# A change to a kernel

A Trainium2 kernel in raw Bass. Each change is traced through the code before it is run; then its result is given, and at the end why.

## The inputs

From the reference program:

~~~python
kernel_name = 'mk_adj_preln_d1_adj_r2_3fd27f'
_drawn_inputs = setup_inputs
def setup_inputs(seed: int=0):
    np.random.seed(seed)
    _w = jnp.asarray
    def _rec_inputs():
        import jax
        import jax.numpy as jnp
        _gk = jax.random.key(seed)
        x = -9.29e-06 + 0.01 * jax.random.normal(jax.random.fold_in(_gk, 1), (8192, 128), jnp.float32)
        _a = jax.random.bernoulli(jax.random.fold_in(_gk, 2), 0.000976562, (8192, 8192))
        _af = _a.astype(jnp.float32)
        adj = _af
        return (x, adj)
    x, adj = _rec_inputs()
    def _L0_gnn_setup():
        import jax, jax.numpy as jnp
        import numpy as np
        N = 2048
        IN_C = 128
        OUT_C = 128
        H = 4
        D = OUT_C // H
        C_CURV = 1.0
        EPS = 1e-15
        MAX_TANH_ARG = 1.0 - 1e-05
        NEG_INF = -1e+30
        def logmap0(x, c):
            sqrt_c = jnp.sqrt(c)
            xn = jnp.maximum(jnp.linalg.norm(x, axis=-1, keepdims=True), EPS)
            arg = jnp.minimum(sqrt_c * xn, MAX_TANH_ARG)
            return jnp.arctanh(arg) * x / (sqrt_c * xn)
        def expmap0(v, c):
            sqrt_c = jnp.sqrt(c)
            vn = jnp.maximum(jnp.linalg.norm(v, axis=-1, keepdims=True), EPS)
            return jnp.tanh(sqrt_c * vn) * v / (sqrt_c * vn)
        key = jax.random.key(seed)
        k_x, k_adj, k_w, k_al, k_ar = jax.random.split(key, 5)
        x = 0.01 * jax.random.normal(k_x, (N, IN_C), dtype=jnp.float32)
        adj = (jax.random.uniform(k_adj, (N, N)) < 0.004).astype(jnp.float32)
        lim_w = float(np.sqrt(6.0 / (IN_C + OUT_C)))
        W = jax.random.uniform(k_w, (OUT_C, IN_C), minval=-lim_w, maxval=lim_w, dtype=jnp.float32)
        lim_a = float(np.sqrt(6.0 / (H + D)))
        a_l = jax.random.uniform(k_al, (H, D), minval=-lim_a, maxval=lim_a, dtype=jnp.float32)
        a_r = jax.random.uniform(k_ar, (H, D), minval=-lim_a, maxval=lim_a, dtype=jnp.float32)
        bias = jnp.zeros((OUT_C,), dtype=jnp.float32)
        return {'x': x, 'adj': adj, 'W': W, 'a_l': a_l, 'a_r': a_r, 'bias': bias}
    _L0_gnn_all = _L0_gnn_setup()
    _L0_gnn_in = {k: v for k, v in _L0_gnn_all.items() if k in ('W', 'a_l', 'a_r', 'bias')}
    del _L0_gnn_all
    return {'x': x, 'adj': adj, 'L0_gnn_W': _L0_gnn_in['W'], 'L0_gnn_a_l': _L0_gnn_in['a_l'], 'L0_gnn_a_r': _L0_gnn_in['a_r'], 'L0_gnn_bias': _L0_gnn_in['bias']}
def setup_inputs(seed=0):
    import zlib
    import numpy as np
    out = dict(_drawn_inputs(seed))
    spreads = {'L0_gnn_bias': (0.0, 0.1)}
    factors = {}
    for name, (base, spread) in spreads.items():
        noise = np.random.default_rng([zlib.crc32(name.encode()), seed]).standard_normal(out[name].shape)
        drawn = base * np.exp(spread * noise) if base else spread * noise
        out[name] = jnp.asarray(drawn.astype(out[name].dtype))
    for name, factor in factors.items():
        out[name] = (out[name] * factor).astype(out[name].dtype)
    return out
~~~

## The kernel

This version passes the check below. Parts that the changes do not touch are left out, as marked.

~~~python
from contextlib import ExitStack
import concourse.bass as bass
from concourse import mybir
P = 128
ALU = mybir.AluOpType
ACT = mybir.ActivationFunctionType
AX = mybir.AxisListType.X
F32 = mybir.dt.float32
BF16 = mybir.dt.bfloat16
I32 = mybir.dt.int32
U32 = mybir.dt.uint32
HEADS = 4
BITS = 8
SEG = 64
SLOTS = 24
NEAR = 12
OCT = 8
ROUNDS = SLOTS // 8
# ... lines 19 to 23 left out
NEG = -1e30
class Steps:
    def __init__(self, eng, sem, base=0, apart=False):
        self.eng, self.sem, self.base, self.n, self.apart = eng, sem, base, 0, apart
    def done(self, ins):
        self.n += 1
        ins.then_inc(self.sem, 1)
    def wait(self):
        self.eng.wait_ge(self.sem, self.base + self.n)
        if self.apart:
            self.eng.nop(nofuse=True)
def build(nc, x, adj, W, a_l, a_r, bias, ident_d, packw_d, posrow_d, onesrow_d, selfid_d, headsel_d, colid_d, ltri_d, allones_d, iota_e_d, out):
    N, D = x.shape
    T = N // P
    PAIRS = T // 2
    WORDS = N // BITS
    NCH = N // CHUNK
    BPC = CHUNK // WORDS
    NSEG = WORDS // SEG
    CANDS = NSEG * 8
    HD = D // HEADS
    ROW = D + HEADS
    RW = ROW + HEADS
    PIECE = 16
    NPIECE = T // PIECE
# ... lines 49 to 61 stand in the diff
        def sb(name, shape, dt=F32):
            return ctx.enter_context(nc.sbuf_tensor(name, shape, dt))
        def ps(name, shape, dt=F32):
            return ctx.enter_context(nc.psum_tensor(name, shape, dt))
        def sem(name):
            return ctx.enter_context(nc.semaphore(name))
# ... lines 68 to 70 left out
        onesrow = sb("onesrow", [3, P], BF16)
        selfid = sb("selfid", [P, T])
# ... lines 73 to 79 stand in the diff
        X = sb("X", [P, T, D])
        H = sb("H", [P, T, RW])
        adjbuf = sb("adjbuf", [P, 2, NCH, CHUNK])
        signs = sb("signs", [P, NCH, CHUNK], BF16)
        GG = sb("GG", [P, 2 * NEAR + OVER, ROW])
        G = GG[:, 0:2 * NEAR, :].rearrange("p (b k) r -> p b k r", b=2)
        GV = GG[:, 2 * NEAR:, :]
        mean = sb("mean", [P, T])
        stat = sb("stat", [P, 2, T])
# ... lines 89 to 113 stand in the diff
        rowmax = sb("rowmax", [P, OCT, HEADS])
        den = sb("den", [P, OCT, HEADS])
        kept_o = sb("kept_o", [P, 2, OCT, D])
        kept = kept_o[:, 0, :, :]
# ... lines 118 to 122 left out
        more = sb("more", [P, OCT], BF16)
        moref = sb("moref", [P, OCT])
# ... lines 125 to 127 left out
        far = sb("far", [P, OCT, OVER + HEADS])
        place = sb("place", [P, OCT, P])
        placeT = rT[:, :, :].rearrange("p b n -> p (b n)").rearrange("p (t e) -> p t e", e=P)
        vfar = sb("vfar", [P, OVER + HEADS])
        vinv = sb("vinv", [P, OVER])
# ... lines 133 to 138 stand in the diff
        m12 = sb("m12", [P, 2, OCT, HEADS])
        c12 = sb("c12", [P, 2, OCT, HEADS])
# ... lines 141 to 143 left out
        eo = place
        nrm = sb("nrm", [P, OCT])
        root8 = sb("root8", [P, OCT])
        norm8 = sb("norm8", [P, OCT])
        tanh8 = sb("tanh8", [P, OCT])
# ... lines 149 to 165 stand in the diff
        pen8 = sb("pen8", [P, 8])
        lg8 = sb("lg8", [P, 9, HEADS])
        prob8 = sb("prob8", [P, 9, HEADS])
        newmax = sb("newmax", [P, HEADS])
        oldmax = sb("oldmax", [P, HEADS])
# ... lines 171 to 178 stand in the diff
        x_landed = [sem(f"x_landed{i}") for i in range(NPIECE)]
        w_landed = sem("w_landed")
# ... lines 181 to 200 left out
        scaled = sem("scaled")
        table_stored = sem("table_stored")
# ... lines 203 to 213 stand in the diff
        summed = sem("summed")
        sums_kept = sem("sums_kept")
        more_made = sem("more_made")
        ranked = sem("ranked")
        vl_step = sem("vl_step")
# ... lines 219 to 233 left out
        maxima_ready = sem("maxima_ready")
        scales_ready = sem("scales_ready")
# ... lines 236 to 241 stand in the diff
        tanh_ready = sem("tanh_ready")
        flags_step = sem("flags_step")
# ... lines 244 to 280 left out
        def along(ap, n):
            return ap.unsqueeze(2).broadcast_to([ap.shape[0], ap.shape[1], n])
# ... lines 283 to 286 left out
        MAXROUNDS = N // 8
# ... lines 288 to 291 left out
        def control(eng, t):
# ... lines 293 to 296 left out
            base = eng.value_load(ctl[0:1, bass.ds(t, 1), 2], min_val=0, max_val=T * MAXROUNDS)
# ... lines 298 to 309 left out
        def _(sp):
# ... lines 311 to 321 left out
            for dst, src in ((packw[:, :, :], packw_d), (posrow[:, :], posrow_d), (onesrow[:, :], onesrow_d),
# ... lines 323 to 325 left out
                sp.dma_start(dst, src).then_inc(const_landed, 16)
# ... lines 327 to 333 left out
            with sp.Fori(1, PAIRS) as pair:
                for b in range(2):
                    for c in range(NCH):
                        sp.wait_ge(signed, pair * (2 * NCH) + (b * NCH + c + 1 - 2 * NCH))
                        load_adj(pair * 2 + b, b, c)
            with sp.If(any_flagged(sp) > 0):
                sp.dma_start(colid, colid_d.broadcast_to([P, N])).then_inc(colid_landed, 16)
                with sp.Fori(0, T) as t:
                    flag, rank, _ = control(sp, t)
                    with sp.If(flag > 0):
                        sp.wait_ge(slow_free, rank + 1)
                        sp.dma_start(slow_keys, adj[bass.ds(t * P, P), :]).then_inc(slow_adj, 16)
                        sp.dma_start(slow_own, table[bass.ds(t * P, P), :]).then_inc(slow_adj, 16)
                        sp.dma_start(slow_x, x[bass.ds(t * P, P), :]).then_inc(slow_adj, 16)
                        sp.wait_ge(out_stored, 16 * (T // OCT))
                        sp.wait_ge(slow_out_ready, rank + 1)
                        sp.dma_start(out[bass.ds(t * P, P), :], slow_out).then_inc(slow_stored, 16)
                        sp.wait_ge(slow_stored, rank * 16 + 16)
                        sp.nop(nofuse=True)
            sp.wait_ge(out_stored, 16 * (T // OCT))
        @block.gpsimd
        def _(pool):
            nc.gpsimd.memset(GGflat[:, :], 0.0).then_inc(cleared, 1)
            pool.wait_ge(table_stored, 16 * NPIECE)
            def fetch(buf, index, done):
                for k in range(NEAR):
                    nc.gpsimd.indirect_dma_start(
# ... lines 361 to 376 stand in the diff
                    with pool.If(flag > 0):
                        count = round_count(pool, t, rank)
                        for r in round_loop(pool, count):
                            with pool.If(r < count):
                                pool.wait_ge(round_lists, base + r + 1)
                                pool.nop(nofuse=True)
                                for k in range(8):
                                    nc.gpsimd.indirect_dma_start(
                                        G[:, 0, k, :], None, table,
                                        bass.IndirectOffsetOnAxis(ap=idx8[:, k:k + 1], axis=0),
                                        bounds_check=N - 1, oob_is_err=False).then_inc(round_gathered, 16)
        @block.scalar
        def _(act):
            def sign(t, b, first=False):
                for c in range(NCH):
                    act.wait_ge(adj_landed[b * NCH + c], (t - b) * 8 + 16)
                    if not first:
                        act.wait_ge(packed, t * NCH + (c + 1 - NCH))
                    nc.scalar.activation(signs[:, c, :], adjbuf[:, b, c, :], ACT.Sign, bias=neg_tiny[:, :]) \
                        .then_inc(signed, 1)
            def keep(quad):
                act.wait_ge(h_done, quad + 1)
                for j in range(2):
                    last = nc.scalar.copy(H[:, 4 * quad + 2 * j:4 * quad + 2 * j + 2, :],
                                          po[:, j, 0:2 * RW].rearrange("p (t c) -> p t c", c=RW))
                last.then_inc(h_read, 1)
            act.wait_ge(tiny_set, 1)
            for i in range(NPIECE):
# ... lines 405 to 409 left out
                nc.scalar.activation(squares, centred_piece(i % 2), ACT.Square).then_inc(squared, 1)
                act.wait_ge(relu_ready, i + 1)
                act.wait_ge(sq_read, 2 * i + 1)
                nc.scalar.activation(squares, centred_piece(i % 2), ACT.Square).then_inc(squared, 1)
                for j in range(PIECE // 4):
                    quad = i * (PIECE // 4) + j
                    act.wait_ge(turned, quad + 1)
                    if quad >= 2:
                        act.wait_ge(h_done, quad - 1)
                    nc.scalar.copy(rT[:, quad % 2, :], pt[:, quad % 2, :]).then_inc(rT_ready, 1)
# ... lines 420 to 427 left out
            nc.scalar.activation(sm[:, 2, :], sm[:, 1, :], ACT.Ln, bias=1.0, scale=1.0).then_inc(logs_ready, 1)
            nc.scalar.activation(sm[:, 3, :], sm[:, 1, :], ACT.Ln, bias=1.0, scale=-1.0).then_inc(logs_ready, 1)
            def keep_sums(g, j):
                if j == 0:
                    act.wait_ge(merged, g + 1)
                act.wait_ge(summed, g * OCT + (j + 1 + FREE))
                nc.scalar.copy(kept[:, j, :], po[:, j % 2, 0:D]).then_inc(sums_kept, 1)
# ... lines 435 to 445 stand in the diff
                    act.wait_ge(out_ready, g)
                    act.dma_start(out_t[:, bass.ds((g - 1) * OCT, OCT), :], X[:, bass.ds((g - 1) * OCT, OCT), :]) \
                        .then_inc(out_stored, 16)
            def octet(g, first, last):
                for j in range(OCT):
# ... lines 451 to 465 stand in the diff
                            nc.scalar.copy(placeT[:, 4 * h:4 * h + 4, :].rearrange("p t e -> p (t e)"),
                                           pt[:, 0, :]).then_inc(placeT_ready, 1)
                keep_sums(g, OCT - 1)
# ... lines 469 to 475 stand in the diff
                octet(g, False, False)
            octet(T // OCT - 1, False, True)
            for n in range(len(POLISH)):
                polish(T // OCT, n)
            with act.If(any_flagged(act) > 0):
                with act.Fori(0, T) as t:
                    flag, rank, base = control(act, t)
                    with act.If(flag > 0):
                        count = round_count(act, t, rank)
                        for r in round_loop(act, count):
                            with act.If(r < count):
                                act.wait_ge(round_logits, base + r + 1)
                                nc.scalar.activation(prob8[:, :, :], lg8[:, :, :], ACT.Exp).then_inc(round_probs, 1)
                        act.wait_ge(slow_o, rank + 1)
                        nc.scalar.activation(eo[:, 0, :], o[:, 0, :], ACT.Exp, scale=-1.0).then_inc(slow_expo, 1)
                        act.wait_ge(slow_nrm, rank + 1)
                        nc.scalar.activation(root8[:, 0:1], nrm[:, 0:1], ACT.Sqrt).then_inc(slow_root, 1)
# ... lines 493 to 495 left out
        def _(pe):
            pe.wait_ge(w_landed, 16 * 5)
            nc.tensor.transpose(pt[:, 0, 0:P], wraw[:, :], ident[:, :]).then_inc(w_turned, 1)
# ... lines 499 to 502 left out
            def turn(quad, b, first):
                pe.wait_ge(relu_ready, quad // (PIECE // 4) + 1)
                if not first:
                    pe.wait_ge(rT_ready, quad - 1)
                for j in range(4):
                    tt = (quad % (PIECE // 4)) * 4 + j
                    last = nc.tensor.transpose(pt[:, b, j * P:(j + 1) * P],
                                               centred_piece(quad // (PIECE // 4) % 2)[:, tt, :], ident[:, :])
                last.then_inc(turned, 1)
            def project(quad, b):
# ... lines 513 to 515 left out
                for j in range(4):
                    last = nc.tensor.matmul(po[:, j // 2, (j % 2) * RW:(j % 2 + 1) * RW],
                                            rT[:, b, j * P:(j + 1) * P], waug[:, :], start=True, stop=True)
                last.then_inc(h_done, 1)
            def pack(t, b):
                if not isinstance(t, int) or t >= 2:
                    pe.wait_ge(keys_read, t - 1)
                for half in range(WORDS // 512):
                    nc.tensor.matmul(keys[:, b, half * 512:(half + 1) * 512], onesrow[:, :],
                                     posrow[:, half * 512:(half + 1) * 512], start=True, stop=False)
                for c in range(NCH):
                    pe.wait_ge(signed, t * NCH + (c + 1))
                    for k in range(BPC):
                        for half in range(WORDS // 512):
                            at = k * WORDS + half * 512
                            last = nc.tensor.matmul(keys[:, b, half * 512:(half + 1) * 512],
                                                    packw[:, c * BPC + k, :], signs[:, c, at:at + 512],
                                                    start=False, stop=(c * BPC + k == BITS - 1))
                    last.then_inc(packed, 1)
# ... lines 535 to 544 left out
            def sums(t, b):
                pe.wait_ge(sums_kept, t + (FREE - 1))
                pe.wait_ge(weighted, t + 1)
                for k in range(NEAR):
                    nc.tensor.matmul(po[:, b, 0:D], ident[:, :], G[:, b, k, 0:D], start=(k == 0), stop=False)
                nc.tensor.matmul(po[:, b, 0:D], ident[:, :], selfp[:, b, :], start=False, stop=True) \
# ... lines 551 to 557 stand in the diff
                                     more[:, j:j + 1].broadcast_to([P, OCT - 1 - j]), start=False, stop=False)
# ... lines 559 to 561 left out
                for j in range(OCT):
                    last = nc.tensor.matmul(pt[:, 1, 16:16 + OVER + HEADS], place[:, j, :], far[:, j, :],
                                            start=(j == 0), stop=(j == OCT - 1))
                last.then_inc(far_moved, 1)
                for h in range(2):
                    if h:
                        pe.wait_ge(placeT_ready, g * 2 + 1)
                    for j in range(4):
                        last = nc.tensor.transpose(pt[:, 0, j * P:(j + 1) * P], place[:, 4 * h + j, :], ident[:, :])
                    last.then_inc(place_turned, 1)
            def overflow_sums(g):
                pe.wait_ge(placeT_ready, g * 2 + 2)
                pe.wait_ge(vweighted, g + 1)
                for k in range(OVER):
                    last = nc.tensor.matmul(pt[:, 0, 0:D], ident[:, :], GV[:, k, 0:D], start=(k == 0),
                                            stop=(k == OVER - 1))
                last.then_inc(vsummed, 1)
            def send_back(g):
                pe.wait_ge(vres_ready, g + 1)
                pe.wait_ge(sums_kept, g * OCT + (OCT + FREE))
# ... lines 582 to 584 left out
                for j in range(OCT):
                    last = nc.tensor.matmul(pt[:, j // 4, (j % 4) * D:(j % 4 + 1) * D], placeT[:, j, :], vres[:, 0:D],
                                            start=True, stop=True)
                last.then_inc(sent_back, 1)
            def octet(g, last):
                for j in range(OCT):
# ... lines 591 to 602 stand in the diff
                octet(g, False)
            octet(T // OCT - 1, True)
            pe.wait_ge(main_done, 1)
            nc.tensor.matmul(po[0:1, 0, 0:T], ones[:, :], rowflag[:, :], start=True, stop=True) \
# ... lines 607 to 615 left out
        def _(dve):
# ... lines 617 to 625 left out
            V.tensor_copy(waug[:, 0:D], pt[:, 0, 0:P])
# ... lines 627 to 659 stand in the diff
                                     ALU.logical_shift_right))
                step(V.tensor_copy(wf[:, :, :], wi[:, :, :]))
                for r in range(PEEL):
                    bits = wf[:, :, :].bitcast(I32)
                    dec.done(V.tensor_scalar(topbit[:, :, :], bits, 0x7F800000, None, ALU.bitwise_and))
                    step(V.tensor_scalar(bitno[:, :, :], bits, 23, WORDS.bit_length() - 1,
                                         ALU.logical_shift_right, ALU.logical_shift_left))
# ... lines 667 to 678 stand in the diff
                dec.done(V.tensor_copy(over4[:, :, 3:4], top[:, :, SLOTS - 1:SLOTS]))
# ... lines 680 to 695 stand in the diff
                st.done(V.tensor_reduce(mean[:, here], X[:, here, :], AX, ALU.add))
                st.wait()
                st.done(V.tensor_scalar(mean[:, here], mean[:, here], 1.0 / D, None, ALU.mult))
                st.wait()
# ... lines 700 to 702 left out
                V.tensor_tensor(piece, X[:, here, :], along(mean[:, here], D), ALU.subtract).then_inc(centred, 1)
                dve.wait_ge(squared, 2 * i + 1)
                V.tensor_reduce(stat[:, 0, here], squares, AX, ALU.add).then_inc(sq_read, 1)
                V.tensor_scalar(piece, piece, 0.0, None, ALU.max).then_inc(relu_ready, 1)
                dve.wait_ge(squared, 2 * i + 2)
                V.tensor_reduce(stat[:, 1, here], squares, AX, ALU.add).then_inc(sq_read, 1)
            for i in range(NPIECE):
# ... lines 710 to 717 stand in the diff
            dve.wait_ge(sq_read, 2 * NPIECE)
# ... lines 719 to 741 left out
            small(V.tensor_tensor(lp, lp, rstd, ALU.mult))
            dve.wait_ge(h_read, QUADS)
            for i in range(NPIECE):
# ... lines 745 to 770 stand in the diff
                pr = prob[:, b, :, :]
                rows = G[:, b, :, 0:D].rearrange("p k (h d) -> p k h d", h=HEADS)
                V.tensor_tensor(rows, rows, pr[:, 0:NEAR, :].unsqueeze(3)
                                .broadcast_to([P, NEAR, HEADS, HD]), ALU.mult)
# ... lines 775 to 781 stand in the diff
                    vl.done(ins)
                    vl.wait()
                vl.done(V.tensor_scalar(nomore[:, :], moref[:, :], -1.0, -NEG, ALU.add, ALU.mult))
# ... lines 785 to 790 left out
                for j in range(OCT):
                    last = V.tensor_scalar(place[:, j, :], iota_e[:, :], dest[:, j:j + 1], None, ALU.is_equal)
                last.then_inc(placed, 1)
                dve.wait_ge(far_moved, g + 1)
                step(V.tensor_copy(vfar[:, :], pt[:, 1, 16:16 + OVER + HEADS]))
                step(V.tensor_scalar(vinv[:, :], vfar[:, 0:OVER], 0.5, None, ALU.is_lt))
# ... lines 797 to 802 stand in the diff
                def step(ins):
# ... lines 804 to 815 stand in the diff
                                ALU.subtract).then_inc(vlogits_ready, 1)
                dve.wait_ge(vprobs_ready, g + 1)
                rows = GV[:, :, 0:D].rearrange("p k (h d) -> p k h d", h=HEADS)
# ... lines 819 to 824 left out
                va.wait()
                dve.nop(nofuse=True).then_inc(vres_ready, 1)
                assert va.n == N_VATT, va.n
            def merge(g):
                me = Steps(dve, merge_step, g * N_MERGE)
                def step(ins):
                    me.done(ins)
                    me.wait()
# ... lines 833 to 852 left out
                me.done(V.tensor_tensor(heads(o[:, :, :]), pt[:, :, :].rearrange("p b (c d) -> p (b c) d", d=HD),
                                        along(flat(c2), HD), ALU.mult))
                me.wait()
                V.tensor_tensor(o[:, :, :], o[:, :, :], kept[:, :, :], ALU.add).then_inc(merged, 1)
# ... lines 857 to 863 stand in the diff
                if part == 0:
                    dve.wait_ge(merged, g + 1)
                    V.tensor_tensor(o[:, :, :], o[:, :, :], biasb[:, :].unsqueeze(1).broadcast_to([P, OCT, D]),
# ... lines 867 to 879 stand in the diff
                    po_.done(V.reciprocal(scale8[:, :], norm8[:, :]))
                    po_.wait()
                else:
                    dve.wait_ge(tanh_ready, g)
                    step(V.tensor_tensor(scale8[:, :], scale8[:, :], tanh8[:, :], ALU.mult))
                    step(V.tensor_tensor(o[:, :, :], o[:, :, :], along(scale8[:, :], D), ALU.mult))
                    xs = X[:, bass.ds((g - 1) * OCT, OCT), :]
                    step(V.tensor_tensor(xs, xs, o[:, :, :], ALU.add))
                    dve.nop(nofuse=True).then_inc(out_ready, 1)
                    assert po_.n == N_POL, po_.n
# ... lines 890 to 912 stand in the diff
            octet(T // OCT - 1, False, True)
            for n in range(len(POLISH)):
                polish(T // OCT, n)
            fl = Steps(dve, flags_step)
            def flagstep(ins):
                fl.done(ins)
                fl.wait()
            V.memset(ones[:, :], 1.0)
            V.tensor_scalar(rowflag[:, :], over[:, :], 1.0, None, ALU.is_ge).then_inc(main_done, 1)
# ... lines 922 to 925 left out
            def slow_tile(t, rank, base):
                SLOW, ROUND = 12, 19
                sl = Steps(dve, slow_step, rank * SLOW, apart=True)
                def step(ins):
                    sl.done(ins)
                    sl.wait()
                heads = "p (h d) -> p h d"
                e_l = H[:, bass.ds(t, 1), ROW:RW]
# ... lines 934 to 951 left out
                for r in round_loop(dve, count):
                    with dve.If(r < count):
# ... lines 954 to 967 left out
                        L = lg8[:, 0:8, :]
# ... lines 969 to 1020 left out
            with dve.If(any_flagged(dve) > 0):
# ... lines 1022 to 1025 left out
                with dve.Fori(0, T) as t:
# ... lines 1027 to 1033 left out
                    flag, rank, base = control(dve, t)
                    with dve.If(flag > 0):
                        slow_tile(t, rank, base)
def kernel(x, adj, L0_gnn_W, L0_gnn_a_l, L0_gnn_a_r, L0_gnn_bias):
# ... lines 1038 to 1041 left out
    N = 8192
# ... lines 1043 to 1069 left out
~~~

## The check

Each version is built for the chip and then run in the instruction-level simulator with its race detector on. The run must end, and the outputs must be finite and agree with the reference within bounds. A version can fail by a data race, a semaphore race, a deadlock, NaN or inf, wrong values, a read of memory that it has not written, or a refusal by the build. The simulator fills memory that was never written with NaN and refuses most reads of bytes that still belong to an earlier tile.

## Change 1, to the kernel above

~~~diff
--- before.py
+++ after.py
@@ -49,13 +49,14 @@
     QUADS = T // 4
     EXPO = 127 * WORDS
     ENTRIES = PEEL * SLOTS
-    N_EXT, N_DEC, N_ATT, N_VL, N_VATT, N_MERGE = 2 * ROUNDS, 39, 6, 9, 6, 11
-    N_POL = 10
-    POLISH = (0, 1, 2, 3)
-    POLISH_ACT = (0, 2, 3, 4)
+    N_WORDS, N_DEC, N_ATT, N_VL, N_VATT, N_MERGE = 21, 74, 4, 10, 5, 11
+    N_POL = 6
+    POLISH = (0, 1, 2, 3, 4)
+    POLISH_ACT = (1, 2, 3, 4, 5)
     EARLY = (1, 3)
     VAT = 6
     OVER = SLOTS - NEAR
+    AHEAD = 7
     FREE = 2
     table = nc.dram_tensor("table", (N, ROW), F32, kind="Internal").ap()
     with ExitStack() as ctx:
@@ -73,7 +74,6 @@
         headsel = sb("headsel", [P, HEADS])
         biasb = sb("biasb", [P, D])
         neg_tiny = sb("neg_tiny", [P, 1])
-        wraw = sb("wraw", [P, D])
         acol = sb("acol", [P, 2])
         ablk = sb("ablk", [P, 2 * HEADS])
         waug = sb("waug", [P, RW])
@@ -89,25 +89,27 @@
         root = sb("root", [P, 2, T])
         sm = sb("sm", [P, 8, T])
         rT = sb("rT", [P, 2, 512])
-        cand = sb("cand", [P, CANDS])
-        cand2 = sb("cand2", [P, CANDS])
-        words = sb("words", [P, 2, SLOTS])
-        keyi = sb("keyi", [P, 2, SLOTS], I32)
-        posi = sb("posi", [P, 2, SLOTS], I32)
-        wi = sb("wi", [P, 2, SLOTS], I32)
-        wf = sb("wf", [P, 2, SLOTS])
-        topbit = sb("topbit", [P, 2, SLOTS], I32)
-        bitno = sb("bitno", [P, 2, SLOTS], I32)
-        ents = sb("ents", [P, 2, ENTRIES])
-        notself = sb("notself", [P, 2, ENTRIES])
-        ents2 = sb("ents2", [P, 2, ENTRIES])
-        top = sb("top", [P, 2, SLOTS])
-        topc = sb("topc", [P, 2, SLOTS])
-        inv = sb("inv", [P, 2, SLOTS])
-        idxf = sb("idxf", [P, 2, SLOTS])
-        idx = sb("idx", [P, 2, 2, SLOTS], U32)
-        pen = sb("pen", [P, 2, 2, SLOTS])
-        over4 = sb("over4", [P, 2, 4])
+        cand = sb("cand", [P, 4, CANDS])
+        wraw = cand[:, 0, :]
+        cand2 = sm[:, :, :].rearrange("p (t a) n -> p t (a n)", t=4)
+        words = sb("words", [P, 4, SLOTS])
+        keyi = sb("keyi", [P, 4, SLOTS], I32)
+        posi = sb("posi", [P, 4, SLOTS], I32)
+        wi = sb("wi", [P, 4, SLOTS], I32)
+        wf = sb("wf", [P, 4, SLOTS])
+        topbit = sb("topbit", [P, 4, SLOTS], I32)
+        bitno = sb("bitno", [P, 4, SLOTS], I32)
+        ents = sb("ents", [P, 4, ENTRIES])
+        ents2 = cand2[:, :, 0:ENTRIES]
+        top = sb("top", [P, 4, SLOTS])
+        topc = sb("topc", [P, 4, SLOTS])
+        inv = sb("inv", [P, 4, SLOTS])
+        pen = sb("pen", [P, 4, NEAR])
+        idxf = sb("idxf", [P, 4, NEAR])
+        idx = sb("idx", [P, 2, 4, NEAR], U32)
+        maskel = sb("maskel", [P, 2, 4, NEAR, HEADS])
+        over4 = sb("over4", [P, 4, 4])
+        selfl = sb("selfl", [P, T, HEADS])
         over = sb("over", [P, T])
         lg = sb("lg", [P, 2, NEAR + 1, HEADS])
         prob = sb("prob", [P, 2, NEAR + 1, HEADS])
@@ -133,6 +135,7 @@
         vidxf = sb("vidxf", [P, OVER])
         vidx = sb("vidx", [P, OVER], U32)
         vpen = sb("vpen", [P, OVER])
+        vmaskel = sb("vmaskel", [P, OVER, HEADS])
         vlg = sb("vlg", [P, OVER, HEADS])
         vprob = sb("vprob", [P, OVER, HEADS])
         vres = sb("vres", [P, D + 2 * HEADS])
@@ -149,17 +152,17 @@
         scale8 = sb("scale8", [P, OCT])
         ones = sb("ones", [P, 1])
         rowflag = sb("rowflag", [P, T])
-        flagrow = sb("flagrow", [1, T])
+        spare = cand[0:1, :, :].rearrange("p t n -> p (t n)")
+        flagrow = spare[:, 0:T]
         anyflag = sb("anyflag", [1, 1])
         anyi = sb("anyi", [1, 1], I32)
-        tally = sb("tally", [1, T + 1, 2])
-        ctl = sb("ctl", [1, T, 3], I32)
+        tally = spare[:, T:3 * T + 2].rearrange("p (t c) -> p t c", c=2)
+        ctl = spare[:, 4 * T:7 * T].bitcast(I32).rearrange("p (t c) -> p t c", c=3)
         degree = sb("degree", [P, 1])
         maxdeg = sb("maxdeg", [1, 1])
         degi = sb("degi", [1, 1], I32)
-        rounds = sb("rounds", [1, T], I32)
+        rounds = spare[:, 7 * T:8 * T].bitcast(I32)
         top8 = sb("top8", [P, 8])
-        topc8 = sb("topc8", [P, 8])
         inv8 = sb("inv8", [P, 8])
         idxf8 = sb("idxf8", [P, 8])
         idx8 = sb("idx8", [P, 8], U32)
@@ -171,8 +174,7 @@
         rmax8 = sb("rmax8", [P, HEADS])
         den8 = sb("den8", [P, HEADS])
         sum8 = sb("sum8", [P, HEADS])
-        acc = sb("acc", [P, D])
-        part = sb("part", [P, D])
+        acc, part = kept[:, 2, :], kept[:, 3, :]
         keys = ps("keys", [P, 2, WORDS])
         po = ps("po", [P, 2, 512])
         pt = ps("pt", [P, 2, 512])
@@ -203,11 +205,11 @@
         signed = sem("signed")
         packed = sem("packed")
         keys_read = sem("keys_read")
-        ext_step = sem("ext_step")
         dec_step = sem("dec_step")
         lists_ready = sem("lists_ready")
         gathered = [sem("gathered0"), sem("gathered1")]
         att_step = sem("att_step")
+        dens_made = sem("dens_made")
         logits_ready = sem("logits_ready")
         probs_ready = sem("probs_ready")
         weighted = sem("weighted")
@@ -236,6 +238,9 @@
         merged = sem("merged")
         o_ready = sem("o_ready")
         expo_ready = sem("expo_ready")
+        silu_step = sem("silu_step")
+        silu_ready = sem("silu_ready")
+        o_squared = sem("o_squared")
         norms_ready = sem("norms_ready")
         norms_rooted = sem("norms_rooted")
         norms_kept = sem("norms_kept")
@@ -361,16 +366,16 @@
                         buf[:, k, :], None, table, bass.IndirectOffsetOnAxis(ap=index[:, k:k + 1], axis=0),
                         bounds_check=N - 1, oob_is_err=False).then_inc(done, 16)
             with pool.Fori(0, T // OCT) as g:
-                for i in range(OCT // 2):
-                    if 2 * i == VAT:
+                for i in range(OCT):
+                    if i == VAT:
                         pool.wait_ge(vlists_ready, g + 1)
                         pool.nop(nofuse=True)
                         fetch(GV[:, :, :], vidx[:, :], vgathered)
-                    pool.wait_ge(lists_ready, g * (OCT // 2) + (i + 1))
-                    for b in range(2):
-                        pool.wait_ge(summed, g * OCT + (2 * i + b - 1 + FREE))
-                        pool.nop(nofuse=True)
-                        fetch(G[:, b, :, :], idx[:, i % 2, b, :], gathered[b])
+                    if i % 4 == 0:
+                        pool.wait_ge(lists_ready, g * 2 + (i // 4 + 1))
+                    pool.wait_ge(summed, g * OCT + (i - 1 + FREE))
+                    pool.nop(nofuse=True)
+                    fetch(G[:, i % 2, :, :], idx[:, i // 4, i % 4, :], gathered[i % 2])
             with pool.If(any_flagged(pool) > 0):
                 with pool.Fori(0, T) as t:
                     flag, rank, base = control(pool, t)
@@ -435,11 +440,18 @@
             def polish(g, part):
                 if part == 0:
                     act.wait_ge(o_ready, g)
-                    nc.scalar.activation(eo[:, :, :], o[:, :, :], ACT.Exp, scale=-1.0).then_inc(expo_ready, 1)
+                    nc.scalar.activation(eo[:, :, :], o[:, :, :], ACT.Exp, scale=-1.0).then_inc(silu_step, 1)
+                    act.wait_ge(silu_step, g * 2 - 1)
+                    nc.scalar.activation(eo[:, :, :], eo[:, :, :], ACT.Ln, bias=1.0).then_inc(silu_step, 1)
+                    act.wait_ge(silu_step, g * 2)
+                    nc.scalar.activation(eo[:, :, :], eo[:, :, :], ACT.Exp, scale=-1.0).then_inc(expo_ready, 1)
                 elif part == 1:
+                    act.wait_ge(silu_ready, g)
+                    nc.scalar.activation(eo[:, :, :], o[:, :, :], ACT.Square).then_inc(o_squared, 1)
+                elif part == 2:
                     act.wait_ge(norms_ready, g)
                     nc.scalar.activation(root8[:, :], nrm[:, :], ACT.Sqrt).then_inc(norms_rooted, 1)
-                elif part == 2:
+                elif part == 3:
                     act.wait_ge(norms_kept, g)
                     nc.scalar.activation(tanh8[:, :], norm8[:, :], ACT.Tanh).then_inc(tanh_ready, 1)
                 else:
@@ -451,15 +463,15 @@
                     t = g * OCT + j
                     act.wait_ge(logits_ready, t + 1)
                     nc.scalar.activation(prob[:, j % 2, :, :], lg[:, j % 2, :, :], ACT.Exp).then_inc(probs_ready, 1)
+                    if j:
+                        keep_sums(g, j - 1)
                     if not first and j in POLISH_ACT:
                         polish(g, POLISH_ACT.index(j))
-                    if j:
-                        keep_sums(g, j - 1)
                     if j == VAT:
                         act.wait_ge(vlogits_ready, g + 1)
                         nc.scalar.activation(vprob[:, :, :], vlg[:, :, :], ACT.Exp).then_inc(vprobs_ready, 1)
-                    if not last or j + 5 < OCT:
-                        sign(t + 5, (j + 1) % 2)
+                    if not last:
+                        sign(t + AHEAD + 1, (j + AHEAD + 1) % 2)
                     if j == 3:
                         for h in range(2):
                             act.wait_ge(place_turned, g * 2 + (h + 1))
@@ -469,7 +481,7 @@
                 act.wait_ge(maxima_ready, g + 1)
                 nc.scalar.activation(c12[:, :, :, :], m12[:, :, :, :], ACT.Exp).then_inc(scales_ready, 1)
             act.nop(nofuse=True).then_inc(sums_kept, FREE)
-            for t in range(len(EARLY), 5):
+            for t in range(len(EARLY), AHEAD + 1):
                 sign(t, t % 2)
             octet(0, True, False)
             with act.Fori(1, T // OCT - 1) as g:
@@ -551,7 +563,7 @@
                     .then_inc(summed, 1)
             def overflow_lists(g):
                 pe.wait_ge(merged, g + 1)
-                pe.wait_ge(more_made, g * (OCT // 2) + OCT // 2)
+                pe.wait_ge(more_made, g * 2 + 2)
                 nc.tensor.matmul(pt[:, 1, 0:OCT], ltri[:, :], more[:, :], start=True, stop=False)
                 for j in range(OCT - 1):
                     nc.tensor.matmul(pt[:, 1, j + 1:OCT], allones[:, :],
@@ -591,12 +603,12 @@
                     sums(g * OCT + j, j % 2)
                     if j == VAT:
                         overflow_sums(g)
-                    if not last or j + 5 < OCT:
-                        pack(g * OCT + (j + 5), (j + 1) % 2)
+                    if not last:
+                        pack(g * OCT + (j + AHEAD + 1), (j + AHEAD + 1) % 2)
                     if j == 3:
                         overflow_lists(g)
                 send_back(g)
-            for t in range(len(EARLY), 5):
+            for t in range(len(EARLY), AHEAD + 1):
                 pack(t, t % 2)
             pe.nop(nofuse=True).then_inc(summed, FREE)
             with pe.Fori(0, T // OCT - 1) as g:
@@ -627,33 +639,41 @@
             V.tensor_copy(waug[:, D:RW], pt[:, 1, 0:2 * HEADS]).then_inc(waug_ready, 1)
             dve.wait_ge(cleared, 1)
             def topk(steps, dst, src, spare, imm):
-                for r in range(ROUNDS):
-                    if r:
-                        steps.wait()
-                    dve.nop(nofuse=True)
-                    steps.done(V.max(dst[:, 8 * r:8 * r + 8], src))
-                    if r < ROUNDS - 1:
-                        steps.wait()
-                        dve.nop(nofuse=True)
-                        steps.done(V.match_replace(spare, dst[:, 8 * r:8 * r + 8], src, imm))
+                for phase in range(2 * ROUNDS - 1):
+                    before = steps.base + steps.n
+                    r = phase // 2
+                    for i in range(4):
+                        if phase and i == 0:
+                            dve.wait_ge(steps.sem, before - 1)
+                            dve.nop(nofuse=True)
+                        elif i == (3 if phase else 0):
+                            dve.wait_ge(steps.sem, before)
+                            dve.nop(nofuse=True)
+                        if phase % 2 == 0:
+                            steps.done(V.max(dst[:, i, 8 * r:8 * r + 8], src[:, i, :]))
+                        else:
+                            steps.done(V.match_replace(spare[:, i, :], dst[:, i, 8 * r:8 * r + 8], src[:, i, :], imm))
+                    if phase % 2:
                         src = spare
-            def extract(t, b):
-                ext = Steps(dve, ext_step, t * N_EXT)
+            def extract(t, i, b):
                 dve.wait_ge(packed, t * NCH + NCH)
                 dve.nop(nofuse=True)
                 for s in range(NSEG):
-                    last = V.max(cand[:, 8 * s:8 * s + 8], keys[:, b, s * SEG:(s + 1) * SEG])
+                    last = V.max(cand[:, i, 8 * s:8 * s + 8], keys[:, b, s * SEG:(s + 1) * SEG])
                 last.then_inc(keys_read, 1)
-                dve.wait_ge(keys_read, t + 1)
-                ext.done(V.tensor_reduce(over4[:, b, 0:1], cand[:, 7:CANDS:8], AX, ALU.max))
-                topk(ext, words[:, b, :], cand[:, :], cand2[:, :], -1.0)
-                assert ext.n == N_EXT
-                ext.wait()
-            def decode(pair, q, at):
-                dec = Steps(dve, dec_step, pair * N_DEC)
+            def decode_words(quad):
+                dec = Steps(dve, dec_step, quad * N_DEC)
+                dve.wait_ge(keys_read, quad * 4 + 4)
+                dec.done(V.tensor_reduce(over4[:, :, 0:1], cand[:, :, 7:CANDS:8], AX, ALU.max))
+                topk(dec, words, cand, cand2, -1.0)
+                assert dec.n == N_WORDS, dec.n
+            def decode_lists(quad, q, at):
+                dec = Steps(dve, dec_step, quad * N_DEC)
+                dec.n = N_WORDS
                 def step(ins):
                     dec.done(ins)
                     dec.wait()
+                dec.wait()
                 step(V.tensor_scalar(keyi[:, :, :], words[:, :, :], float(WORDS), None, ALU.mult))
                 dec.done(V.tensor_scalar(posi[:, :, :], keyi[:, :, :], WORDS - 1, None, ALU.bitwise_and))
                 step(V.tensor_scalar(wi[:, :, :], keyi[:, :, :], WORDS.bit_length() - 1, None,
@@ -667,12 +687,11 @@
                     dec.done(V.tensor_tensor(ents[:, :, r * SLOTS:(r + 1) * SLOTS], bitno[:, :, :], posi[:, :, :],
                                              ALU.add))
                     step(V.tensor_tensor(wf[:, :, :], wf[:, :, :], topbit[:, :, :].bitcast(F32), ALU.subtract))
-                own = along(selfid[:, bass.ds(pair * 2, 2)], ENTRIES)
                 step(V.tensor_scalar(ents[:, :, :], ents[:, :, :], 1.0 - EXPO, None, ALU.add))
-                step(V.tensor_tensor(notself[:, :, :], ents[:, :, :], own, ALU.not_equal))
-                step(V.tensor_tensor(ents[:, :, :], ents[:, :, :], notself[:, :, :], ALU.mult))
-                for b in range(2):
-                    topk(dec, top[:, b, :], ents[:, b, :], ents2[:, b, :], -2.0 * EXPO)
+                for i in range(4):
+                    dec.done(V.scalar_tensor_tensor(ents[:, i, :], ents[:, i, :], selfid[:, bass.ds(quad * 4 + i, 1)],
+                                                    ents[:, i, :], ALU.not_equal, ALU.mult))
+                topk(dec, top, ents, ents2, -2.0 * EXPO)
                 dec.done(V.tensor_reduce(over4[:, :, 2:3], wf[:, :, :], AX, ALU.max))
                 dec.done(V.tensor_copy(over4[:, :, 1:2], words[:, :, SLOTS - 1:SLOTS]))
                 dec.wait()
@@ -680,16 +699,22 @@
                 dec.done(V.tensor_scalar(topc[:, :, :], top[:, :, :], 0.0, None, ALU.max))
                 dec.done(V.tensor_scalar(inv[:, :, :], top[:, :, :], 0.5, None, ALU.is_lt))
                 dec.wait()
-                dec.done(V.tensor_reduce(over[:, bass.ds(pair * 2, 2)], over4[:, :, :], AX, ALU.max))
-                dec.done(V.tensor_copy(far[:, at:at + 2, 0:OVER], topc[:, :, NEAR:SLOTS]))
-                dec.done(V.tensor_copy(far[:, at:at + 2, OVER:OVER + HEADS], H[:, bass.ds(pair * 2, 2), ROW:RW]))
-                V.tensor_scalar(moref[:, at:at + 2], top[:, :, NEAR], 0.5, None, ALU.is_gt)
-                V.tensor_scalar(more[:, at:at + 2], top[:, :, NEAR], 0.5, None, ALU.is_gt).then_inc(more_made, 1)
-                dec.done(V.tensor_scalar(pen[:, q, :, :], inv[:, :, :], NEG, None, ALU.mult))
-                step(V.scalar_tensor_tensor(idxf[:, :, :], inv[:, :, :], float(N + 1), topc[:, :, :], ALU.mult,
-                                            ALU.add))
+                dec.done(V.scalar_tensor_tensor(idxf[:, :, :], inv[:, :, 0:NEAR], float(N + 1), topc[:, :, 0:NEAR],
+                                                ALU.mult, ALU.add))
+                step(V.tensor_scalar(pen[:, :, :], inv[:, :, 0:NEAR], NEG, None, ALU.mult))
                 V.tensor_scalar(idx[:, q, :, :], idxf[:, :, :], -1.0, None, ALU.add).then_inc(lists_ready, 1)
-                return dec.n
+                e_l = H[:, bass.ds(quad * 4, 4), ROW:RW]
+                dec.done(V.tensor_copy(maskel[:, q, :, :, :], e_l.unsqueeze(2).broadcast_to([P, 4, NEAR, HEADS])))
+                dec.done(V.tensor_reduce(over[:, bass.ds(quad * 4, 4)], over4[:, :, :], AX, ALU.max))
+                dec.done(V.tensor_copy(far[:, at:at + 4, 0:OVER], topc[:, :, NEAR:SLOTS]))
+                dec.done(V.tensor_copy(far[:, at:at + 4, OVER:OVER + HEADS], e_l))
+                V.tensor_scalar(moref[:, at:at + 4], top[:, :, NEAR], 0.5, None, ALU.is_gt)
+                V.tensor_scalar(more[:, at:at + 4], top[:, :, NEAR], 0.5, None, ALU.is_gt).then_inc(more_made, 1)
+                dec.wait()
+                flatel = maskel[:, q, :, :, :].rearrange("p t k h -> p (t k) h")
+                step(V.tensor_tensor(flatel, flatel, along(pen[:, :, :].rearrange("p t k -> p (t k)"), HEADS),
+                                     ALU.add))
+                assert dec.n == N_DEC, dec.n
             def stats(i):
                 here = slice(i * PIECE, (i + 1) * PIECE)
                 dve.wait_ge(x_landed[i], 16)
@@ -710,8 +735,8 @@
                 stats(i)
             dve.nop(nofuse=True).then_inc(merged, 1)
             dve.wait_ge(const_landed, 16 * 8)
-            extract(0, 0)
-            extract(1, 1)
+            extract(0, 0, 0)
+            extract(1, 1, 1)
             def small(ins):
                 st.done(ins)
                 st.wait()
@@ -745,26 +770,30 @@
                 here = slice(i * PIECE, (i + 1) * PIECE)
                 V.tensor_tensor(H[:, here, :], H[:, here, :], along(lp[:, here], RW), ALU.mult).then_inc(scaled, 1)
             dve.wait_ge(scaled, NPIECE)
-            decode(0, 0, 0)
-            def weigh_logits(g, j, q):
+            small(V.tensor_tensor(selfl[:, :, :], H[:, :, D:ROW], H[:, :, ROW:RW], ALU.add))
+            small(V.scalar_tensor_tensor(selfl[:, :, :], selfl[:, :, :], 0.2, selfl[:, :, :], ALU.mult, ALU.max))
+            extract(2, 2, 0)
+            extract(3, 3, 1)
+            decode_words(0)
+            decode_lists(0, 0, 0)
+            for t in range(4, AHEAD):
+                extract(t, t % 4, t % 2)
+            def weigh_logits(g, j):
                 t, b = g * OCT + j, j % 2
                 att = Steps(dve, att_step, t * N_ATT)
                 def step(ins):
                     att.done(ins)
                     att.wait()
-                own = H[:, bass.ds(t, 1), :]
-                e_l = H[:, bass.ds(t, 1), ROW:RW]
+                L = lg[:, b, :, :]
+                near = L[:, 0:NEAR, :]
+                att.done(V.tensor_copy(L[:, NEAR:NEAR + 1, :], selfl[:, bass.ds(t, 1), :]))
                 dve.wait_ge(gathered[b], (t - b) * (8 * NEAR) + 16 * NEAR)
-                L = lg[:, b, :, :]
-                att.done(V.tensor_tensor(L[:, 0:NEAR, :], G[:, b, :, D:ROW],
-                                         e_l.broadcast_to([P, NEAR, HEADS]), ALU.add))
-                step(V.tensor_tensor(L[:, NEAR:NEAR + 1, :], own[:, :, D:ROW], e_l, ALU.add))
-                Lf = L.rearrange("p k h -> p (k h)")
-                step(V.scalar_tensor_tensor(Lf, Lf, 0.2, Lf, ALU.mult, ALU.max))
-                step(V.tensor_tensor(L[:, 0:NEAR, :], L[:, 0:NEAR, :], along(pen[:, q, b, 0:NEAR], HEADS), ALU.add))
+                step(V.tensor_tensor(near, G[:, b, :, D:ROW], maskel[:, j // 4, j % 4, :, :], ALU.add))
+                step(V.scalar_tensor_tensor(near, near, 0.2, near, ALU.mult, ALU.max))
                 step(V.tensor_reduce(rowmax[:, j, :], L.rearrange("p k h -> p h k"), AX, ALU.max))
                 V.tensor_tensor(L, L, rowmax[:, j:j + 1, :].broadcast_to([P, NEAR + 1, HEADS]),
                                 ALU.subtract).then_inc(logits_ready, 1)
+                assert att.n == N_ATT
             def weigh_rows(g, j):
                 t, b = g * OCT + j, j % 2
                 dve.wait_ge(probs_ready, t + 1)
@@ -775,7 +804,7 @@
                 V.tensor_tensor(selfp[:, b, :].rearrange("p (h d) -> p h d", h=HEADS),
                                 H[:, bass.ds(t, 1), 0:D].rearrange("p u (h d) -> p (u h) d", h=HEADS),
                                 along(pr[:, NEAR, :], HD), ALU.mult).then_inc(weighted, 1)
-                V.tensor_reduce(den[:, j, :], pr.rearrange("p k h -> p h k"), AX, ALU.add).then_inc(att_step, 1)
+                V.tensor_reduce(den[:, j, :], pr.rearrange("p k h -> p h k"), AX, ALU.add).then_inc(dens_made, 1)
             def overflow_lists(g):
                 vl = Steps(dve, vl_step, g * N_VL)
                 def step(ins):
@@ -797,6 +826,9 @@
                 vl.done(V.tensor_scalar(vpen[:, :], vinv[:, :], NEG, None, ALU.mult))
                 step(V.scalar_tensor_tensor(vidxf[:, :], vinv[:, :], float(N + 1), vfar[:, 0:OVER], ALU.mult, ALU.add))
                 V.tensor_scalar(vidx[:, :], vidxf[:, :], -1.0, None, ALU.add).then_inc(vlists_ready, 1)
+                vl.done(V.tensor_tensor(vmaskel[:, :, :], along(vpen[:, :], HEADS),
+                                        vfar[:, OVER:OVER + HEADS].unsqueeze(1).broadcast_to([P, OVER, HEADS]),
+                                        ALU.add))
                 assert vl.n == N_VL, vl.n
             def overflow_weigh(g):
                 va = Steps(dve, vatt_step, g * N_VATT)
@@ -804,12 +836,10 @@
                     va.done(ins)
                     va.wait()
                 dve.wait_ge(vgathered, g * (16 * OVER) + 16 * OVER)
-                step(V.tensor_tensor(vlg[:, :, :], GV[:, :, D:ROW],
-                                     vfar[:, OVER:OVER + HEADS].unsqueeze(1).broadcast_to([P, OVER, HEADS]),
-                                     ALU.add))
+                dve.wait_ge(vl_step, g * N_VL + N_VL)
+                step(V.tensor_tensor(vlg[:, :, :], GV[:, :, D:ROW], vmaskel[:, :, :], ALU.add))
                 Lf = vlg[:, :, :].rearrange("p k h -> p (k h)")
                 step(V.scalar_tensor_tensor(Lf, Lf, 0.2, Lf, ALU.mult, ALU.max))
-                step(V.tensor_tensor(vlg[:, :, :], vlg[:, :, :], along(vpen[:, :], HEADS), ALU.add))
                 vmax = vres[:, D + HEADS:D + 2 * HEADS]
                 step(V.tensor_reduce(vmax, vlg[:, :, :].rearrange("p k h -> p h k"), AX, ALU.max))
                 V.tensor_tensor(vlg[:, :, :], vlg[:, :, :], vmax.unsqueeze(1).broadcast_to([P, OVER, HEADS]),
@@ -857,7 +887,7 @@
                 assert me.n == N_MERGE, me.n
             def polish(g, part):
                 po_ = Steps(dve, pol_step, (g - 1) * N_POL)
-                po_.n = (0, 0, 5, 7)[part]
+                po_.n = (0, 0, 1, 1, 3)[part]
                 def step(ins):
                     po_.done(ins)
                     po_.wait()
@@ -867,13 +897,13 @@
                                     ALU.add).then_inc(o_ready, 1)
                 elif part == 1:
                     dve.wait_ge(expo_ready, g)
-                    step(V.tensor_scalar(eo[:, :, :], eo[:, :, :], 1.0, None, ALU.add))
-                    step(V.reciprocal(eo[:, :, :], eo[:, :, :]))
-                    step(V.tensor_tensor(o[:, :, :], o[:, :, :], eo[:, :, :], ALU.mult))
-                    step(V.tensor_tensor(eo[:, :, :], o[:, :, :], o[:, :, :], ALU.mult))
-                    step(V.tensor_reduce(nrm[:, :], eo[:, :, :], AX, ALU.add))
-                    dve.nop(nofuse=True).then_inc(norms_ready, 1)
+                    po_.done(V.tensor_tensor(o[:, :, :], o[:, :, :], eo[:, :, :], ALU.mult))
+                    po_.wait()
+                    dve.nop(nofuse=True).then_inc(silu_ready, 1)
                 elif part == 2:
+                    dve.wait_ge(o_squared, g)
+                    V.tensor_reduce(nrm[:, :], eo[:, :, :], AX, ALU.add).then_inc(norms_ready, 1)
+                elif part == 3:
                     dve.wait_ge(norms_rooted, g)
                     step(V.tensor_scalar(norm8[:, :], root8[:, :], EPS_NORM, None, ALU.max))
                     dve.nop(nofuse=True).then_inc(norms_kept, 1)
@@ -890,23 +920,22 @@
             def octet(g, first, last):
                 for j in range(OCT):
                     t = g * OCT + j
-                    weigh_logits(g, j, (j // 2) % 2)
+                    weigh_logits(g, j)
+                    if not last or j + AHEAD < OCT:
+                        extract(t + AHEAD, (j + AHEAD) % 4, (j + AHEAD) % 2)
                     weigh_rows(g, j)
                     if j == VAT:
                         overflow_weigh(g)
                     if not first and j in POLISH:
-                        polish(g, j)
-                    if not last or j + 4 < OCT:
-                        extract(t + 4, j % 2)
-                    if j % 2 and (not last or j + 4 < OCT):
-                        decode(g * (OCT // 2) + (j // 2 + 2), (j // 2) % 2, (j + 3) % OCT)
+                        polish(g, POLISH.index(j))
+                    if not last or j < 2:
+                        if j % 4 == 0:
+                            decode_words(g * 2 + (j // 4 + 1))
+                        elif j % 4 == 1:
+                            decode_lists(g * 2 + (j // 4 + 1), (j // 4 + 1) % 2, (j // 4 + 1) % 2 * 4)
                     if j == 3:
                         overflow_lists(g)
                 merge(g)
-            for pair in range(1, 2):
-                extract(2 * pair, 0)
-                extract(2 * pair + 1, 1)
-                decode(pair, pair % 2, 2 * pair)
             octet(0, True, False)
             with dve.Fori(1, T // OCT - 1) as g:
                 octet(g, False, False)
~~~

### Trace

1. The hunks in order.
- Constants: N_WORDS=21, N_DEC=74, N_ATT=4, N_VL=10, N_VATT=5, N_POL=6, five POLISH parts, AHEAD=7.
- Buffers: `cand` becomes [P,4,128]; `wraw`, `flagrow`, `tally`, `ctl` and `rounds` live in it; `cand2` and `ents2` live in `sm`; the lists hold four tiles; `maskel`, `selfl` and `vmaskel` are new; `notself` and `topc8` go; `acc`, `part` move into `kept`.
- Semaphores: `ext_step` goes; `dens_made`, `silu_step`, `silu_ready`, `o_squared` come.
- Pool fetches per tile, with one list wait per four tiles.
- ACT: sigmoid by Exp, Ln, Exp; Square on ACT; signs eight tiles ahead.
- PE: packs eight ahead; `more_made` per quad.
- DVE: interleaved `topk`, extract and decode split, masks folded into e_l, five-part polish, new octet order.

2. Shapes. N=8192 gives T=64, WORDS=1024, NSEG=16, CANDS=128. `sm` is [P,8,64]; "p (t a) n -> p t (a n)" with t=4 gives rows of 2*64=128, which merge contiguously. The old N_DEC is 4+4*PEEL+3+10+3+2+3+2=39, so PEEL=3 and ENTRIES=72, which fits in 128. The `spare` row has 512 words: flagrow 0:64, tally 64:194 (65*2), ctl 256:448, rounds 448:512. No overlap.

3. Step counts. `topk` makes 5 phases of 4, so words are 1+20=21. The lists add 4, 12, 1, 4, 20, 3 (three `over4` writes), 2 (`topc`, `inv`), 2 (`idxf`, `pen`), 4 (`maskel`, `over`, two `far`) and 1: 53, total 74. Attention: copy, add, leaky, reduce = 4. Overflow lists 9+1, overflow attention 6-1. Polish: 1, then `norm8` and reciprocal to 3, then three to 6. The starts (0,0,1,1,3) agree.

4. Do the partial waits in `topk` cover each read? At phase 1, `before` is base+5 for words. Item 0 waits 4, which covers the maxima of items 0 to 2; items 1 and 2 issue under that. Item 3 waits 5, its own maximum. Only DVE increments the semaphore, and its queue is strict FIFO by the Trainium skill's PSUM page. In phase 2, `spare[:, i]` was written one phase before, under the same waits. Phase 0 waits for everything at item 0.

5. Aliases of live data. `wraw` is `cand[:, 0, :]`. PE reads it before DVE copies `waug` from `pt`, and `extract(0, 0, 0)` comes later. `cand2` is first written in `decode_words(0)`, after `dve.wait_ge(scaled, NPIECE)`, which follows the last printed read of `lp`. The two `selfl` steps use `small`, which waits. Next quads: `extract(8)` overwrites `cand[:, 0]` at j=1; its readers are phases 0 and 1 of `decode_words(1)` at j=0, covered by the waits of phase 2.

6. Tiles ahead. Prologue: PE packs 2..7 with `keys_read >= t-1`; pack(7) wants 6, and DVE extracts 0..6. ACT's `sign(7)` wants packed 6, thus keys_read 5, thus `extract(4)`, which follows `decode_lists(0)`; that needs nothing later from ACT. Middle, g=3 j=2 (t=26): DVE extracts 33, packed by PE at t=25; PE packs 34 and waits keys_read 33, which extract(32) gave at t=25. Last: g=6 j=7 packs 63, and g=7 j=0 extracts 63 and decodes quad 15; lists at j=1. Nothing is left over.

7. Quad waits. `decode_words(2g+1)` wants keys_read 8g+8, and the extract of tile 8g+7 came just before. At j=4 it wants 8g+12; tile 8g+11 has been extracted. Pool at i=4 wants lists 2g+2, produced at DVE j=1. `idx[:, 1]` is overwritten at j=1, after DVE waited for the gathers of tiles 8g-4..8g-1; `idx[:, 0]` at j=5, after those of 8g..8g+3. `far[:, 0:4]` is overwritten at j=5, after `far_moved` at j=3. `more_made` is 2g+2 by then.

8. Masks. `maskel[:, q]` is copied, `dec.wait()`, then the penalty is added with a wait. Quad 2g is q=0 and 2g+1 is q=1, which `j // 4` reads. An empty slot gives about -1e30, leaky -2e29, and Exp zero; a real one keeps e_l+0. `bounds_check` leaves finite old rows, first cleared by memset. `vmaskel` is covered by `dve.wait_ge(vl_step, g * N_VL + N_VL)`.

9. `selfid[:, bass.ds(quad * 4 + i, 1)]` is now a [P,1] scalar at a register offset. (ents != own)*ents equals the old pair. All operands are SBUF from partition 0. The Trainium skill does not say whether a register offset is barred for a pointer scalar; this remains a small build risk.

10. `dens_made` has no printed waiter. Does merge read `den` of j=7 too early? The reads are in left-out lines. The printed tail multiplies by `c2`, which ACT makes after `maxima_ready`, itself raised by later DVE work. If `den` is read only after such a step, FIFO order covers it. The first read's place is not shown.

11. Polish. ACT j=1: Exp raises silu_step to 2g-1, waited; Ln to 2g, waited; then Exp(-ln(1+e^-o)) is the sigmoid. DVE multiplies and waits its own step, then `silu_ready`. ACT j=2 squares into `eo`; DVE reduces after `o_squared`. `eo` is `place`: its PE readers of the last octet ended before `place_turned`, for which ACT waited. DVE rewrites `place` at j=3, after the reduce and the `norms_rooted` round trip. Each DVE part after part 0 waits for ACT work whose inputs (`logits_ready`, `summed` of the tile before, among others) already stand ahead in DVE order. After the octets both engines run parts 0..4 in order.

12. Does the new ACT order deadlock at j=3 or 6? At j=3 ACT signs t+8, then waits `place_turned`; PE packs first, then ranks; DVE reaches `overflow_lists` after part 3, served by ACT before its sign. At j=6 ACT waits `vlogits_ready` before sign(t+8), while DVE's extract needs only tile t+7. No cycle.

13. Space grows by about 398 words per partition, 1.6 KB; the total cannot be formed. Any use of `topc8` or `notself` in left-out slow lines is not shown. The placing of `acc` and `part` in `kept` rows 2 and 3 matters only in the flagged path, which a mean degree of 8 against 24 slots makes rare.

14. Weighing: no printed line yields a fault. The riskiest access is `topk`'s item 0 reading under `before - 1`, closed by item 3's own wait and FIFO order. The left-out `den` read, the dynamic scalar and the space are residual doubts. The forecast is a pass.

Verdict before the run: it passes the check (chance of passing: 79 in 100).

### Result

The version passed the check.

## Why change 1 passed

A near version failed with a data race:

~~~text
RaceCondition: Single-core race (core 0)
READ(maskel) without proper synchronization with prior op WRITE(maskel) which is DVE instruction #194, but this READ is only synchronized with DVE instructions through #192.
Prior Instruction I-3098 : DVE TensorCopy out=[dt.float32@maskel_set:[[384, 128], [1, 192]]] in=[dt.float32@H_set+132:[[8704, 128], [136, 4], [0, 12], [1, 4]]]  update:S[dec_step]++1
Current Instruction I-3104 : DVE TensorTensor out=[dt.float32@maskel_set:[[384, 128], [1, 192]]] in=[dt.float32@maskel_set:[[384, 128], [1, 192]], dt.float32@pen_set:[[48, 128], [1, 48], [0, 4]]] op=AluOpType.add  update:S[dec_step]++1
~~~

From that version to this one:

~~~diff
--- before.py
+++ after.py
@@ -711,4 +711,5 @@
                 V.tensor_scalar(moref[:, at:at + 4], top[:, :, NEAR], 0.5, None, ALU.is_gt)
                 V.tensor_scalar(more[:, at:at + 4], top[:, :, NEAR], 0.5, None, ALU.is_gt).then_inc(more_made, 1)
+                dec.wait()
                 flatel = maskel[:, q, :, :, :].rearrange("p t k h -> p (t k) h")
                 step(V.tensor_tensor(flatel, flatel, along(pen[:, :, :].rearrange("p t k -> p (t k)"), HEADS),
~~~

The place where the near version broke is the new mask build in `decode_lists`. `maskel[:, q]` is filled by a DVE `tensor_copy` issued with `dec.done`, which only counts, and a later DVE add reads and rewrites the same bytes. The bare `dec.wait()` before `flatel` holds that add until `dec_step` reaches base + 73: 21 word steps plus 52 of the 53 list steps, the copy among them.

The near version lacks only that line. Its last wait before the add came with `step(V.tensor_scalar(pen...))`. The message names the pair: I-3098, the copy out of `H`, and I-3104, the add with `pen`, ordered only through DVE #192 while the copy is #194. With `idx` between them, #192 fits the `pen` write (likely; the message does not name it).

The rule, from the message and the Trainium skill's VectorE page: DVE queue order does not make a same-engine read after write safe; a semaphore wait does. That page also measured one intervening DVE op as enough. Five stand between the pair here, so harm on a chip from the near version is unclear, not run.

The later reader, `weigh_logits`, is covered because the add itself is a `step`. In `topk`, the waits at `before - 1` and then `before` cover every item read, and this run reported no fault there.

The trace in hindsight. Step 8 decided it: it names the copy, `dec.wait()` and the add in that order, the exact pair of the near version's race. Step 14 ranks `topk` as the riskiest access instead, though step 4 closes that correctly. No step that the forecast needs is found false, but two are loose. Step 5 omits the `over4` reduce in `decode_words` from the readers of `cand`; the same waits cover it. Step 14 says that item 3's wait closes item 0's read, while item 0's own wait at `before - 1` does so, as step 4 has it. Recounted: 21 + 53 = 74 steps, waits of 4 and 5 at phase 1, lists 2g+2, tile 63 packed at g=6 j=7 and extracted at g=7 j=0, and growth of 398 words. Steps 9, 10 and 13 rested on silence or left-out lines. The pass settles for the check that the register-offset scalar builds, that the space fits and that the `den` read raises no race; whether the run took the rare flagged path is not shown, so the values there may be untested.

To carry over. When a Vector-engine buffer is filled by an instruction that only increments and a later Vector instruction updates it in place, check that a wait that covers the fill, or an explicit drain, stands between them; queue order and unrelated instructions in between do not satisfy the check.
